# A change to a kernel

A Trainium2 kernel in raw Bass. Each change is traced through the code before it is run; then its result is given, and at the end why.

## The inputs

The reference program's inputs, by name, type and shape:

~~~text
L0_attn_hidden_states: float32 [8, 256, 256]
L0_attn_Wi: float32 [256, 256]
L0_attn_Wf: float32 [256, 256]
L0_attn_Wg: float32 [256, 256]
L0_attn_g_norm_weight: float32 [256]
L0_attn_Wo: float32 [256, 256]
L0_ffn_gate_w: float32 [8, 256]
L0_ffn_router_bias: float32 [8]
L0_ffn_W1: float32 [8, 256, 176]
L0_ffn_W3: float32 [8, 256, 176]
L0_ffn_W2: float32 [8, 176, 256]
L0_ffn_sw1: float32 [352, 256]
L0_ffn_sw3: float32 [352, 256]
L0_ffn_sw2: float32 [256, 352]
L1_attn_Wq: float32 [256, 256]
L1_attn_bq: float32 [256]
L1_attn_Wk: float32 [256, 256]
L1_attn_bk: float32 [256]
L1_attn_Wv: float32 [256, 256]
L1_attn_bv: float32 [256]
L1_attn_Wo: float32 [256, 256]
L1_attn_bo: float32 [256]
L1_ffn_gate_w: float32 [256, 16]
L1_ffn_expert_bias: float32 [16]
L1_ffn_shared_gate_w: float32 [256, 128]
L1_ffn_shared_up_w: float32 [256, 128]
L1_ffn_shared_down_w: float32 [128, 256]
L1_ffn_experts_gate_up: float32 [16, 256, 256]
L1_ffn_experts_down: float32 [16, 128, 256]
~~~

## The kernel

This version passes the check below. Parts that the changes do not touch are left out, as marked.

~~~python
import numpy as np
import concourse.bass as bass
from concourse import mybir
from contextlib import ExitStack
F32 = mybir.dt.float32
F16 = mybir.dt.float16
I32 = mybir.dt.int32
U32 = mybir.dt.uint32
ALU = mybir.AluOpType
ACT = mybir.ActivationFunctionType
AX = mybir.AxisListType
P = 128
# ... lines 13 to 15 left out
KD = D // P
# ... lines 17 to 22 left out
B, S = 8, 256
BT = S // P
T = B * S
NTT = T // P
GT = 4
NG = NTT // GT
GW = GT * P
# ... lines 30 to 64 left out
Q = 32
def macaron_kernel(nc, a, out):
    ctx = ExitStack()
    with ctx:
        def sb(name, shape, dt=F32):
            return ctx.enter_context(nc.sbuf_tensor(name, shape, dt))
        def sem(name):
            return ctx.enter_context(nc.semaphore(name))
        X = sb("X", [P, NTT, D])
        XT = sb("XT", [P, KD, T])
        XN = sb("XN", [P, NTT, ROW])
        Y2 = sb("Y2", [P, NTT, D])
        ident = sb("ident", [P, P])
        ones = sb("ones", [P, P])
# ... lines 79 to 81 left out
        tokens16 = sb("tokens16", [P, NTT], F16)
        tokens = sb("tokens", [P, NTT])
# ... lines 84 to 93 left out
        for n, m in (("f0", MOE0), ("f1", MOE1)):
            w2 = w2_at[:, :].rearrange("p (k e d) -> p k e d", k=len(m.KH), e=m.E)
            LAYERS[n] = dict(
                m=m,
                router=sb(n + "_router", [P, KD, Q]),
# ... lines 99 to 112 left out
        st = sb("st", [P, NTT, 6])
        mv = sb("mv", [P, NTT, 2])
        sd = sb("sd", [P, NTT])
        rs = sb("rs", [P, NTT])
        shift = sb("shift", [P, NTT])
        wts = sb("wts", [P, 2, NTT])
        slots = sb("slots", [P, 2, NTT], I32)
# ... lines 120 to 142 left out
        f_score = c(NTT * MAXE)
# ... lines 144 to 148 left out
        f_all = c(2, NTT * MAXE)
        f_oh = c(2, NTT * MAXE)
# ... lines 151 to 153 left out
        f_top = c(2, NTT)
        f_sum = c(NTT)
        f_slotf = c(2, NTT)
# ... lines 157 to 238 left out
        g_sq = c(2, KD, GW)
        g_gw = [c(GW) for _ in range(KD)]
        g_rows = c(P)
        g_ms = c(NTT)
        g_rms = c(NTT)
# ... lines 244 to 256 left out
        bank = [ctx.enter_context(nc.psum_tensor(f"bank{i}", [P, 512], F32)) for i in range(8)]
# ... lines 258 to 263 left out
        order = [("const", [(ident, a["ident"]), (ones, a["ones"]), (ones16, a["ones16"]),
                            (before16, a["before16"]), (iota, a["iota"]),
                            (tokens16, a["tokens16"]), (spare, a["spare"])])]
        for n in ("f0", "h", "f1", "a"):
# ... lines 268 to 278 left out
            elif n == "h":
# ... lines 280 to 312 left out
        def stage(number, kind, prev):
            nd = BY_DVE[kind]
            copies = 2 * NG
            totals = dict(stats=NTT, aggr=NG, stdev=NG, rstd=NG, xn_dve=NG * nd, xn_act=NG * (GT - nd),
                          xT_psum=copies, xT=copies)
            mixes = kind in LAYERS
            if kind == "a":
                totals |= {k: len(UNITS) for k in ("aggr", "stdev", "rstd")}
# ... lines 321 to 323 left out
            if mixes:
                m = LAYERS[kind]["m"]
                nk, tiles = len(m.KS), m.TILES
                totals |= dict(combined1=NTT, slotted=NG, rl_psum=NG, rl_copied=NG, lg_psum=NG, scored=NG,
                               route=ROUTE_STEPS + 3 * (tiles // 4) + (FIRST_STEPS if m.FIRST else 0), both=NG, carried=NG, pos_psum=NG, listed=1, list_psum=1, experts=1, starts=1,
                               up=NG * nk, silu=NG * nk, hid=NG * nk, down=NTT, shared_added=NTT)
                if prev is None:
# ... lines 331 to 340 left out
            elif kind == "h":
                totals |= {k: KD * NG for k in ("f_psum", "i_psum", "g_psum", "keep", "in_", "si", "sq", "t1",
                                                "scan", "gw", "so", "t")}
                totals |= dict(ms_psum=NG, ms_rows=NG, ms_back=NG, ms=NG, rms=NG, o_psum=NTT)
            else:
                totals |= dict(q_psum=B, q=B * KD, k_psum=B, k=B * KD, v_psum=B, v=B, s_psum=B * KD,
                               f_psum=B * KD, fT=B * KD, o_psum=B, bo=B, exp=B * 2 * HEADS, pm=B * 2 * HEADS)
                totals |= {k: B * HEADS for k in ("mx", "nm", "ri", "pT_psum")}
                totals |= dict(pT0=B * KD, pT1=B * KD)
            got = {k: count(k, n) for k, n in totals.items()}
            got |= {k: [count(f"{k}{q}", n) for q, n in enumerate(each)] for k, each in lists.items()}
            got |= dict(kind=kind, prev=prev, mixes=mixes, nd=nd, x_new=count(f"x_new{number % 2}", NTT))
            return got
        stages, prev = [], None
        kinds = ["f0", "h", "f0", "f1", "a", "f1"]
        for number, kind in enumerate(kinds):
            prev = stage(number, kind, prev)
            stages.append(prev)
        for s, follows in zip(stages, stages[1:] + [None]):
            s["next"] = follows
# ... lines 361 to 366 stand in the diff
            return bank[0][:, P:] if early(s) and g < EARLY else bank[7][:, :]
        TRANSPOSED_AT = {0: 1, 2: 2, 3: 3}
        def ripe(b, c):
            h = 2 * b + c - 6
            return (h // 4, h % 4) if h >= 0 else (-1, 0)
        out_stored = sem("out_stored")
        def normalised(eng, s, g, t):
            nd = s["nd"]
            if t < nd:
                eng.wait_ge(*s["xn_dve"](nd * g + t + 1))
            else:
                eng.wait_ge(*s["xn_act"]((GT - nd) * g + t - nd + 1))
        HELD = {"f0": 2, "f1": 2}
        HELD_UP = {len(MOE0.KS): 11, len(MOE1.KS): 2}
        def down_bank(s, g, half):
            held = g - HELD[s["kind"]]
            if s["kind"] == "f1":
                return bank[((2, 4), (6, 7), (6, 7), (4, 5))[g][half]]
            return bank[(6, 7)[half] if held < 0 or held % 2 == 0 else (4, 5)[half]]
        def gate_bank(g, k, c):
            return bank[2 + (3 * KD * g + KD * k + c) % 4]
        def beside_choice(g):
            return range(max(g - 2, 0), max(g - 1, 0))
        def of_tile(first, j, width):
            return bank[first + j % 2][:, 0:width]
        def turned_half(r):
            return bank[r][:, 0:2 * KD * HALF].rearrange("p (c n) -> p c n", n=HALF)
        def inner_half(r):
            return bank[4 + r][:, 0:3 * HALF].rearrange("p (c n) -> p c n", n=HALF)
        def lists_bank(s):
            return bank[7]
        def first_bank(s):
            return bank[6][:, 0:2 * LAYERS[s["kind"]]["m"].FIRST]
# ... lines 400 to 410 left out
        def _(sp):
# ... lines 412 to 427 left out
            for n, s in enumerate(stages):
                if not s["mixes"]:
                    continue
                tiles = LAYERS[s["kind"]]["m"].TILES
                E = LAYERS[s["kind"]]["m"].E
                if s["prev"] is None:
# ... lines 434 to 448 left out
                def load_rows(j):
# ... lines 450 to 455 left out
                    if j == 0:
                        if s["prev"] is None:
# ... lines 458 to 491 left out
                for j in range(tiles):
# ... lines 493 to 496 left out
                    elif m.PAIRED and j % 2 and j // 2 - 4 >= RESTS:
# ... lines 498 to 508 left out
                if s["prev"] is None:
# ... lines 510 to 517 left out
            for u in range(2 * NG):
                sp.wait_ge(*last["x_new"](2 * (u + 1)))
# ... lines 520 to 522 left out
        def _(pool):
# ... lines 524 to 530 left out
            def in_turn(s, g, t):
                if early(s) and g == 0:
                    pool.wait_ge(*s["prev"]["s_psum"](12 + t))
                elif s["kind"] == "f0":
                    if g in (1, 2) and t == 0:
                        pool.wait_ge(*s["lg_psum"](g + 2))
                    elif g == 3 and t == 0:
                        pool.wait_ge(*s["up"](9))
                    elif g == 3 and t == 2:
                        pool.wait_ge(*s["down"](GT))
                elif t == 2:
                    if g in (1, 2) and not (early(s) and g == 2):
                        pool.wait_ge(*s["lg_psum"](g + 2))
                    elif g == 3:
# ... lines 545 to 548 left out
                tiles = LAYERS[s["kind"]]["m"].TILES
# ... lines 550 to 573 left out
        def _(act):
            act.wait_ge(eps_set, 1)
            act.activation(unused[:, :], epsc[:, :], ACT.Sqrt)
            def stdev(s, g):
                act.wait_ge(*s["aggr"](g + 1))
                act.activation(sd[:, bass.ds(g * GT, GT)], mv[:, bass.ds(g * GT, GT), 1], ACT.Sqrt,
                               bias=epsc[:, :]).then_inc(s["stdev"].sem, 1)
            def normalise(s, g):
                act.wait_ge(*s["shift"](g + 1))
                for i in range(GT * g + s["nd"], GT * (g + 1)):
                    act.activation(XN[:, i, 0:D], X[:, i, :], ACT.Identity, scale=rs[:, i:i + 1],
                                   bias=shift[:, i:i + 1]).then_inc(s["xn_act"].sem, 1)
            def unit_stdev(s, n):
                first, end = UNITS[n]
                act.wait_ge(*s["aggr"](n + 1))
                act.activation(sd[:, first:end], mv[:, first:end, 1], ACT.Sqrt, bias=epsc[:, :]).then_inc(s["stdev"].sem, 1)
# ... lines 590 to 594 left out
            def copy_pair(s, g, h, b):
                act.wait_ge(*s["xT_psum"](2 * g + h + 1))
                at = (GT * g + 2 * h) * P
                act.activation(XT[:, :, at:at + 2 * P], bank[b][:, :].rearrange("p (k n) -> p k n", k=KD),
                               ACT.Copy).then_inc(s["xT"].sem, 1)
            def copy_pairs(s, g, banks):
                copy_pair(s, g, 0, banks[0])
                copy_pair(s, g, 1, banks[1])
            def logits(s, g):
                act.wait_ge(*s["rl_psum"](g + 1))
                act.activation(lgT, logits_bank(s, g)[:, 0:P], ACT.Copy).then_inc(s["rl_copied"].sem, 1)
            def score(s, g):
                E = LAYERS[s["kind"]]["m"].E
                act.wait_ge(*s["lg_psum"](g + 1))
                act.activation(f_score[:, g * GT * E:(g + 1) * GT * E].rearrange("p (t e) -> p t e", e=E),
                               scores_bank(s, g)[:, 0:P].rearrange("p (t q) -> p t q", q=Q)[:, :, 0:E],
                               ACT.Sigmoid).then_inc(s["scored"].sem, 1)
            def mixture(s):
                L = LAYERS[s["kind"]]
                m = L["m"]
                nk = len(m.KS)
                def shared_silu(n):
                    kp = m.KS[n % nk]
                    act.wait_ge(*s["up"](n + 1))
# ... lines 619 to 625 stand in the diff
                    if not (early(s) and g == EARLY):
                        copy_pairs(s, g, (0, 1))
                    if g and nk > 1:
                        shared_silu(2 * g - 2)
                        shared_silu(2 * g - 1)
                    if g == 0 and nk > 1:
                        stdev(s, g + 1)
                    if nk == 1:
                        act.activation(unused[:, :], epsc[:, :], ACT.Sigmoid)
                    logits(s, g)
                    if nk == 1:
                        score(s, g)
                    if g + 1 < NG and not (g == 0 and nk > 1):
                        stdev(s, g + 1)
                    if nk > 1:
                        score(s, g)
                    if g + 1 < NG:
                        normalise(s, g + 1)
                    if nk == 1:
                        for n in beside_choice(g):
# ... lines 646 to 650 left out
                def xT(j):
# ... lines 652 to 654 left out
                    act.activation(xsT[j % places], of_tile(0, j, D).rearrange("p (k n) -> p k n", k=KD),
                                   ACT.Copy).then_inc(s["r_xT"].sem, 1)
# ... lines 657 to 661 left out
                def y(j):
# ... lines 663 to 666 left out
                    act.activation(ys[q], of_tile(6, j, D), ACT.Copy).then_inc(s["r_y"].sem, 1)
                def xT_halves(a):
                    act.wait_ge(*s["r_xT_psum"](a + 2))
                    act.wait_ge(*s["r_up"](a + 2 - places))
                    for r, rows in enumerate(HALVES):
                        act.activation(n_xT[a % places // 2][:, :, rows], turned_half(r), ACT.Copy).then_inc(s["r_xT"].sem, 1)
# ... lines 673 to 679 left out
                def split_pair(a):
# ... lines 681 to 686 left out
                    elif m.LAG == 1:
# ... lines 688 to 690 left out
                def turn_pair(p):
# ... lines 692 to 694 left out
                    for r, rows in enumerate(HALVES):
                        act.activation(p_xT[p % 2][:, :, rows], turned_half(r), ACT.Copy).then_inc(s["r_xT"].sem, 1)
# ... lines 697 to 711 left out
                        xT(j)
                    for j in range(m.FULL):
                        full_tile(j)
                    for a in range(m.FULL, m.TILES, 2):
                        split_pair(a)
                for j in range(m.TILES - m.OUT_LAG, m.TILES):
                    y(j)
                for n in range(HELD_UP[nk], NG * nk):
                    shared_silu(n)
            def recurrence(s):
                def forget(g):
                    for c in range(KD):
                        n = KD * g + c
                        act.wait_ge(*s["f_psum"](n + 1))
                        if g:
                            act.wait_ge(*s["scan"](n - KD + 1))
                        act.activation(g_keep[c], gate_bank(g, 0, c)[:, :], ACT.Sigmoid).then_inc(s["keep"].sem, 1)
                        act.activation(g_in[c], gate_bank(g, 0, c)[:, :], ACT.Sigmoid, scale=-1.0).then_inc(s["in_"].sem, 1)
                def squares(g):
# ... lines 731 to 737 stand in the diff
                        act.activation(g_si[c], gate_bank(g, 1, c)[:, :], ACT.Silu).then_inc(s["si"].sem, 1)
                def gate(g, c):
                    n = KD * g + c
                    act.wait_ge(*s["g_psum"](n + 1))
                    if g >= 2:
                        act.wait_ge(*s["ms_psum"](g - 1))
                    act.activation(g_sq[:, g % 2, c, :], gate_bank(g, 2, c)[:, :], ACT.Square).then_inc(s["sq"].sem, 1)
                    if g:
                        act.wait_ge(*s["t"](n - KD + 1))
                    act.activation(g_gw[c], gate_bank(g, 2, c)[:, :], ACT.Copy, scale=hnorm[:, c:c + 1]).then_inc(s["gw"].sem, 1)
                def output(g):
                    for c in range(KD):
                        n = KD * g + c
                        act.wait_ge(*s["scan"](n + 1))
                        if g:
                            act.wait_ge(*s["t"](n - KD + 1))
# ... lines 754 to 760 stand in the diff
                stdev(s, 0)
                copy_pairs(s, 0, (0, 1))
                for g in range(NG):
                    forget(g)
                    if g == 0:
                        stdev(s, 1)
                    else:
                        squares(g - 1)
                    inputs(g)
                    if g + 1 < NG:
                        copy_pair(s, g + 1, 0, 0)
                    gate(g, 0)
                    if g + 1 < NG:
                        copy_pair(s, g + 1, 1, 0)
                    gate(g, 1)
                    output(g)
                    if g + 2 < NG:
# ... lines 778 to 785 stand in the diff
                    act.wait_ge(*s["q_psum"](b + 1))
                    for c in range(KD):
                        act.activation(qT[:, side, c, :], bank[1][:, c * S:(c + 1) * S], ACT.Identity,
                                       bias=abq[:, c:c + 1]).then_inc(s["q"].sem, 1)
                def keys(b, side):
                    act.wait_ge(*s["k_psum"](b + 1))
                    for c in range(KD):
                        act.activation(kT[:, side, c, :], bank[1][:, c * S:(c + 1) * S], ACT.Identity,
                                       bias=abk[:, c:c + 1]).then_inc(s["k"].sem, 1)
                def exps(b, c):
                    for h in range(2):
                        n = HEADS * b + 2 * c + h
                        act.wait_ge(*s["nm"](n + 1))
                        if after(b, 1) or c:
                            act.wait_ge(*s["pT_psum"](n - 1))
                        for q in range(BT):
                            act.activation(pm[h][:, q, :], bank[2 + h][:, q * S:(q + 1) * S], ACT.Exp,
                                           scale=SCORE_SCALE, bias=nm[h][:, q:q + 1],
                                           accum_out=sm[h][:, q:q + 1]).then_inc(s["exp"].sem, 1)
                def copy_pT(b, c):
# ... lines 806 to 808 left out
                    act.activation(pT[0], bank[4][:, :].rearrange("p (k n) -> p k n", k=2),
                                   ACT.Copy).then_inc(s["pT0"].sem, 1)
                def features(b, c, side):
                    act.wait_ge(*s["f_psum"](KD * b + c + 1))
                    act.activation(fT[:, side, c, :], bank[6][:, c * S:(c + 1) * S], ACT.Copy).then_inc(s["fT"].sem, 1)
                def step(b, side):
                    for c in range(KD):
# ... lines 816 to 836 left out
                        if at == 0 and 0 <= g <= EARLY:
                            stdev(follows, g)
                        if at == 1 and 0 <= g <= EARLY:
                            normalise(follows, g)
# ... lines 841 to 858 left out
            for s in stages:
                if s["mixes"]:
                    mixture(s)
                elif s["kind"] == "h":
# ... lines 863 to 866 left out
        def _(pe):
            loaded(pe, "const")
            def keep_busy(n, b):
                for _ in range(n):
                    pe.transpose(bank[b][:, 0:P], ident[:, :], ident[:, :])
            def transpose_pair(s, g, h, b):
                for t in (2 * h, 2 * h + 1):
                    normalised(pe, s, g, t)
                    for k in range(KD):
                        at = k * 2 * P + t % 2 * P
                        last = pe.transpose(bank[b][:, at:at + P], XN[:, GT * g + t, k * P:(k + 1) * P], ident[:, :])
# ... lines 878 to 883 left out
            def logits(s, g):
                L = LAYERS[s["kind"]]
                pe.wait_ge(*s["xT"](2 * (g + 1)))
                for k in range(KD):
                    for t in range(GT):
                        last = pe.matmul(logits_bank(s, g)[t * Q:(t + 1) * Q, 0:P], L["router"][:, k, :],
# ... lines 890 to 895 left out
            def logits_back(s, g):
                pe.wait_ge(*s["rl_copied"](g + 1))
                if early(s) and g == EARLY:
                    pe.wait_ge(*s["prev"]["x_new"](NTT))
                if g:
                    placed(s, g)
                pe.transpose(scores_bank(s, g)[:, 0:P], lgT, ident[:, :]).then_inc(s["lg_psum"].sem, 1)
# ... lines 903 to 914 left out
            def mixture(s):
# ... lines 916 to 918 left out
                def shared_up(n):
# ... lines 920 to 923 left out
                    for w, b in ((L["s1"], 2), (L["s3"], 4)):
                        for k in range(KD):
                            last = pe.matmul(bank[b + n % 2][0:kp, :], w[:, k, c * P:c * P + kp],
                                             XT[:, k, g * GW:(g + 1) * GW], start=(k == 0), stop=(k == KD - 1))
                    last.then_inc(s["up"].sem, 1)
                def shared_down(g):
# ... lines 930 to 933 left out
                    for h in range(2):
                        if g >= HELD[s["kind"]] + 2:
                            pe.wait_ge(*s["shared_added"](GT * (g - 2) + 2 * (h + 1)))
                        elif nk > 1 and 0 < g < HELD[s["kind"]]:
# ... lines 938 to 942 left out
                                                 L["s2"][0:kp, c, :], start=(c == 0), stop=(c == nk - 1))
                            last.then_inc(s["down"].sem, 1)
                def tile_lists():
                    pe.wait_ge(*s["listed"](1))
                    placed(s, NG)
                    if nk == 1:
                        pe.wait_ge(*s["shared_added"](2 * GT))
                    last = pe.matmul(lists_bank(s)[:, 0:3 * HALF], ones[:, :], f_diag[:, :, :].rearrange("p c j -> p (c j)"),
                                     start=True, stop=True)
                    last.then_inc(s["list_psum"].sem, 1)
                def first_lists():
                    pe.wait_ge(*s["first_listed"](1))
                    pe.matmul(first_bank(s), ones[:, :], f_diag1[:, :, 0:m.FIRST].rearrange("p c j -> p (c j)"),
                              start=True, stop=True, skip_group_check=True).then_inc(s["first_psum"].sem, 1)
                for g in range(EARLY if early(s) else 0, NG):
                    if not (early(s) and g == EARLY):
                        transpose_pairs(s, g, (0, 1))
                    if g and nk > 1:
                        shared_up(2 * g - 1)
                        if g > 1:
# ... lines 963 to 968 stand in the diff
                            logits_back(s, g)
                        loaded(pe, s["kind"] + "_shared")
                    if nk > 1:
                        shared_up(2 * g)
                    if nk > 1 and g == 0:
                        positions(s, g)
                    else:
                        logits_back(s, g)
                    if nk == 1:
                        if g == 1:
                            pe.wait_ge(*s["prev"]["shared_added"](NTT))
                        if early(s) or g in (1, 2):
                            shared_up(g - 2 if early(s) else g - 1)
                        elif g == NG - 1:
                            shared_down(0)
                        if m.FIRST and g == NG - 1:
                            first_lists()
                        positions(s, g)
                if nk > 1:
# ... lines 988 to 996 left out
                else:
                    if early(s):
# ... lines 999 to 1001 left out
                def xT(j):
# ... lines 1003 to 1006 left out
                    for k in range(KD):
                        last = pe.transpose(of_tile(0, j, D)[:, k * P:(k + 1) * P], xs[:, q, k * P:(k + 1) * P], ident[:, :])
# ... lines 1009 to 1021 left out
                def xT_halves(a):
# ... lines 1023 to 1025 left out
                    for i in range(2):
                        for k in range(KD):
                            for r, rows in enumerate(HALVES):
                                last = pe.transpose(turned_half(r)[:, 2 * i + k, :],
                                                    xs[rows, (a + i) % R, k * P:(k + 1) * P], ident[rows, rows])
                    last.then_inc(s["r_xT_psum"].sem, 2)
                def hid_halves(a):
                    pe.wait_ge(*s["r_hid"](a + 2))
                    pe.wait_ge(*s["r_hT"](a))
                    for i in range(2):
                        for r, rows in enumerate(HALVES):
                            last = pe.transpose(bank[4 + r][:, i * HALF:(i + 1) * HALF], hh[(a + i) % places][rows, 0:P],
                                                ident[rows, rows])
                    last.then_inc(s["r_hT_psum"].sem, 2)
                def up(j):
# ... lines 1041 to 1043 left out
                    elif nk == 1:
# ... lines 1045 to 1050 left out
                def hid(j):
# ... lines 1052 to 1054 left out
                    for k, kp in enumerate(m.KH):
                        last = pe.transpose(of_tile(4, j, 2 * P)[0:kp, k * P:(k + 1) * P],
                                            hh[j % places][:, k * kp:(k + 1) * kp], ident[:, :])
                    last.then_inc(s["r_hT_psum"].sem, 1)
                def down(j):
# ... lines 1060 to 1062 left out
                    elif j == 1 and m.FIRST:
# ... lines 1064 to 1108 left out
                def turn_pair(p):
# ... lines 1110 to 1113 left out
                    for i in range(2):
                        for k in range(KD):
                            for r, rows in enumerate(HALVES):
                                last = pe.transpose(turned_half(r)[:, 2 * i + k, :],
                                                    xs[rows, (2 * p + i) % R, k * P:(k + 1) * P], ident[rows, rows])
# ... lines 1119 to 1129 left out
                def hid_pair(p):
# ... lines 1131 to 1133 left out
                    for c in range(3):
                        for r, rows in enumerate(HALVES):
                            last = pe.transpose(inner_half(r)[:, c, :], p_h[rows, p % 2, c * P:(c + 1) * P], ident[rows, rows])
# ... lines 1137 to 1200 left out
            def recurrence(s):
                loaded(pe, "h")
                released = [s["in_"], s["in_"], s["si"], s["si"], s["gw"], s["gw"]]
# ... lines 1204 to 1214 left out
                    pe.wait_ge(*s["xT"](2 * g + h))
                    transpose_pair(s, g, h, 0)
                def project(g):
                    pe.wait_ge(*s["xT"](2 * (g + 1)))
                    product(g, 0, 0)
                    product(g, 0, 1)
                    if g:
                        squares(g - 1)
                    else:
                        pe.wait_ge(*s["prev"]["shared_added"](NTT))
                    product(g, 1, 0)
                    product(g, 1, 1)
                    if g:
                        squares_back(g - 1)
                    if g + 1 < NG:
                        next_pair(g + 1, 0)
                    product(g, 2, 0)
                    if g + 1 < NG:
                        next_pair(g + 1, 1)
# ... lines 1234 to 1249 stand in the diff
                        i = GT * g + t
                        if i >= 2:
                            pe.wait_ge(*s["x_new"](i - 1))
                        for c in range(KD):
                            last = pe.matmul(bank[6 + t % 2][:, 0:D], g_t[:, g % 2, c, t * P:(t + 1) * P], hw["wo"][:, c, :],
                                             start=(c == 0), stop=(c == KD - 1))
                        last.then_inc(s["o_psum"].sem, 1)
                transpose_pair(s, 0, 0, 0)
                transpose_pair(s, 0, 1, 1)
                for g in range(NG):
# ... lines 1260 to 1270 stand in the diff
                def project(b, w, psum):
                    for c in range(KD):
                        for k in range(KD):
                            last = pe.matmul(bank[1][:, c * S:(c + 1) * S], aw[w][:, k, c * P:(c + 1) * P],
                                             XT[:, k, b * S:(b + 1) * S], start=(k == 0), stop=(k == KD - 1))
                    last.then_inc(psum.sem, 1)
                def queries(b):
                    pe.wait_ge(*s["xT"](b + 1))
                    if after(b, 1):
                        pe.wait_ge(*s["k"](KD * b))
                    project(b, "wq", s["q_psum"])
                def keys(b):
                    pe.wait_ge(*s["q"](KD * (b + 1)))
                    g, at = ripe(b - 1, 1)
                    if at == 3 and 0 <= g < EARLY:
                        pe.wait_ge(*follows["xT"](2 * (g + 1)))
                    project(b, "wk", s["k_psum"])
                def values(b, side):
                    pe.wait_ge(*s["xT"](b + 1))
                    if after(b, 1):
                        pe.wait_ge(*s["v"](b))
                    if after(b, 3):
                        pe.wait_ge(*s["x_new"](BT * (b - 2)))
                    for t in range(BT):
                        for k in range(KD):
                            last = pe.matmul(bank[7][:, t * D:(t + 1) * D], XT[:, k, (BT * b + t) * P:(BT * b + t + 1) * P],
                                             aw["wv"][:, k, :], start=(k == 0), stop=(k == KD - 1))
                    last.then_inc(s["v_psum"].sem, 1)
                def scores(b, c, side):
                    if c == 0:
                        pe.wait_ge(*s["k"](KD * (b + 1)))
                    if b == 0 and c == 0:
                        pe.wait_ge(*s["prev"]["shared_added"](NTT))
                    if after(b, 1) or c:
                        pe.wait_ge(*s["exp"](BT * (HEADS * b + 2 * c)))
                    for q in range(BT):
                        for h in range(2):
                            r = slice(h * HD, (h + 1) * HD)
                            last = pe.matmul(bank[2 + h][:, q * S:(q + 1) * S], qT[r, side, c, q * P:(q + 1) * P],
                                             kT[r, side, c, :], start=True, stop=True)
                    last.then_inc(s["s_psum"].sem, 1)
                def transpose_weights(b, c):
                    for h in range(2):
# ... lines 1314 to 1317 left out
                        for k in range(BT):
                            for q in range(BT):
                                last = pe.transpose(bank[4 + h][:, k * S + q * P:k * S + (q + 1) * P],
                                                    pm[h][:, q, k * P:(k + 1) * P], ident[:, :])
                        last.then_inc(s["pT_psum"].sem, 1)
                def features(b, c, side):
# ... lines 1324 to 1329 left out
                    for k in range(BT):
                        for h in range(2):
                            at = (2 * c + h) * HD
                            last = pe.matmul(bank[6][h * HD:(h + 1) * HD, c * S:(c + 1) * S], vv[:, side, k, at:at + HD],
                                             pT[h][:, k, :], start=(k == 0), stop=(k == BT - 1))
                    last.then_inc(s["f_psum"].sem, 1)
                def project_out(b, side):
# ... lines 1337 to 1339 left out
                    else:
                        pe.wait_ge(*s["x_new"](BT * b))
                    for t in range(BT):
                        for c in range(KD):
                            last = pe.matmul(bank[7][:, t * D:(t + 1) * D], fT[:, side, c, t * P:(t + 1) * P],
                                             aw["wo"][:, c, :], start=(c == 0), stop=(c == KD - 1))
                    last.then_inc(s["o_psum"].sem, 1)
# ... lines 1347 to 1385 left out
                keep_busy(20, 0)
                pe.wait_ge(*s["prev"]["shared_added"](GT * (NG - 1)))
# ... lines 1388 to 1394 left out
            for s in stages:
                if s["mixes"]:
                    mixture(s)
                elif s["kind"] == "h":
# ... lines 1399 to 1402 left out
        def _(dve):
# ... lines 1404 to 1421 left out
            def combine(s, g):
                late = 2 if s["next"] and s["next"]["kind"] == "f1" else 1
                if g == late and s["kind"] == "f0":
                    for held in range(max(HELD[s["kind"]], 0 if s["next"] and s["next"]["kind"] == "h" else NG - 1), NG):
# ... lines 1426 to 1429 left out
            def combine_pair(s, u):
# ... lines 1431 to 1434 left out
                for i in (2 * u, 2 * u + 1):
                    dve.wait_ge(*s["combined1"](i + 1))
                    dve.scalar_tensor_tensor(X[:, i, :], Y2[:, i, :], wts[:, 1, i:i + 1], X[:, i, :],
                                             ALU.mult, ALU.add).then_inc(s["x_new"].sem, 1)
            def taken(s, g):
                if s["prev"] is None:
                    dve.wait_ge(x_in[g], 16)
                else:
                    if s["prev"]["mixes"]:
                        combine(s["prev"], g)
                    dve.wait_ge(*s["prev"]["x_new"](GT * (g + 1)))
# ... lines 1446 to 1448 left out
            def moments(s, g):
                statistics(s, GT * g, GT * (g + 1))
                aggregate(s, g)
# ... lines 1452 to 1462 left out
            def unit_scales(s, n):
                span = slice(*UNITS[n])
                dve.wait_ge(*s["stdev"](n + 1))
# ... lines 1466 to 1469 left out
            def scales(s, g):
                span = slice(GT * g, GT * (g + 1))
                dve.wait_ge(*s["stdev"](g + 1))
                dve.reciprocal(rs[:, span], sd[:, span]).then_inc(s["rstd"].sem, 1)
                dve.wait_ge(*s["rstd"](g + 1))
                dve.scalar_tensor_tensor(shift[:, span], mv[:, span, 0], -1.0, rs[:, span],
                                         ALU.mult, ALU.mult).then_inc(s["shift"].sem, 1)
            def normalise(s, g):
                for i in range(GT * g, GT * g + s["nd"]):
                    dve.tensor_scalar(XN[:, i, 0:D], X[:, i, :], mv[:, i, 0:1], rs[:, i:i + 1],
                                      ALU.subtract, ALU.mult).then_inc(s["xn_dve"].sem, 1)
            def scale_all(s, g):
                span = slice(GT * g, GT * (g + 1))
                dve.wait_ge(*s["stdev"](g + 1))
                dve.reciprocal(rs[:, span], sd[:, span]).then_inc(s["rstd"].sem, 1)
                dve.wait_ge(*s["rstd"](g + 1))
                normalise(s, g)
            def routing(s):
# ... lines 1488 to 1527 left out
                                          ALU.add).then_inc(s["both"].sem, 1)
# ... lines 1529 to 1544 left out
                def first_lists():
# ... lines 1546 to 1550 left out
                    chain(dve.tensor_tensor_scan(f_cum[:, 0, 1:E + 1], ones[:, 0:E], full, 0.0, ALU.mult, ALU.add))
# ... lines 1552 to 1561 left out
                    dve.tensor_tensor(f_diag1, ident[:, 0:m.FIRST].unsqueeze(1).broadcast_to((P, 2, m.FIRST)),
# ... lines 1563 to 1570 left out
                def tile_lists():
                    if s["prev"] is None:
# ... lines 1573 to 1579 left out
                    chain(dve.tensor_tensor_scan(f_cum[:, 1, 1:E + 1], ones[:, 0:E], full, float(m.FIRST), ALU.mult, ALU.add))
# ... lines 1581 to 1584 left out
                    chain(dve.tensor_tensor_scan(f_bound[:, 2, 1:E + 1], ones[:, 0:E], rest, float(2 * m.FULL), ALU.mult, ALU.add))
# ... lines 1586 to 1599 left out
                    dve.tensor_tensor(f_diag, ident[:, 0:HALF].unsqueeze(1).broadcast_to((P, 3, HALF)),
# ... lines 1601 to 1638 left out
                def weights():
                    tall, every = f_top, by_choice(f_all, 0, NTT)
                    score = f_score[:, 0:NTT * E].rearrange("p (t e) -> p t e", e=E)
                    chain(dve.tensor_tensor(every, by_choice(f_oh, 0, NTT),
                                            score.unsqueeze(1).broadcast_to((P, 2, NTT, E)), ALU.mult))
# ... lines 1644 to 1650 left out
                    chain(dve.scalar_tensor_tensor(wts[:, :, :], tall, 0.5, f_sum.unsqueeze(1).broadcast_to((P, 2, NTT)),
                                                   ALU.mult, ALU.mult))
                def shared_hidden(first, end):
                    for n in range(first, end):
                        g, c = n // nk, n % nk
                        kp = m.KS[c]
                        dve.wait_ge(*s["silu"](n + 1))
                        if n >= HTS:
                            dve.wait_ge(*s["down"](GT * ((n - HTS) // nk + 1)))
                        dve.tensor_tensor(f_HT[0:kp, n % HTS, :], f_sg[n % 2][0:kp, :], bank[4 + n % 2][0:kp, :],
                                          ALU.mult).then_inc(s["hid"].sem, 1)
                return dict(steps=steps, choose=choose, place=place, tile_lists=tile_lists, copy_lists=copy_lists,
                            weights=weights, lanes=lanes, dest=dest, shared_hidden=shared_hidden, limits=limits, first_lists=first_lists,
                            copy_first=copy_first)
            ahead = {}
            def mixture(s):
                L = LAYERS[s["kind"]]
                m = L["m"]
                nk, NT = len(m.KS), m.TILES
                r = ahead["routing"] if early(s) else routing(s)
                steps, choose, place, tile_lists, copy_lists = (r[k] for k in ("steps", "choose", "place", "tile_lists", "copy_lists"))
                weights, lanes, dest, shared_hidden = (r[k] for k in ("weights", "lanes", "dest", "shared_hidden"))
                limits, first_lists, copy_first = r["limits"], r["first_lists"], r["copy_first"]
                def arrive(g):
                    taken(s, g)
                    moments(s, g)
# ... lines 1677 to 1683 stand in the diff
                    finish(0)
                if nk > 1:
                    for g in range(NG):
                        if g:
                            choose(g - 1)
                        if g + 1 < NG:
                            arrive(g + 1)
                        if g == 1:
                            place(g - 1)
                        if g:
                            shared_hidden(2 * g - 2, 2 * g)
                        if g > 1:
                            place(g - 1)
                        if g + 1 < NG:
                            finish(g + 1)
                    choose(NG - 1)
                    shared_hidden(2 * NG - 2, 2 * NG)
                else:
                    for g in range(EARLY if early(s) else 0, NG):
                        if g + 1 < NG:
# ... lines 1704 to 1743 left out
                def hidT_halves(a):
                    dve.wait_ge(*s["r_hT_psum"](a + 2))
                    dve.wait_ge(*s["r_down"](a + 2 - places))
                    for r, rows in enumerate(HALVES):
                        dve.tensor_copy(n_hT[a % places // 2][:, :, rows],
                                        bank[4 + r][:, 0:2 * HALF].rearrange("p (t n) -> p t n", n=HALF)
                                        ).then_inc(s["r_hT"].sem, 1)
                def full_tile(j):
# ... lines 1752 to 1760 left out
                    elif j % 4 == 1 and (j > 1 or nk > 1):
# ... lines 1762 to 1810 left out
                if s["kind"] == "f1":
                    for g in range(HELD["f1"], NG if s["next"] is None else NG - 1):
                        shared_add(s, g)
                elif s["next"]["kind"] != "h":
# ... lines 1815 to 1817 left out
            def recurrence(s):
                def front(g):
                    for c in range(KD):
                        n = KD * g + c
                        dve.wait_ge(*s["si"](n + 1))
# ... lines 1823 to 1837 left out
                def output_scales(g):
                    span = slice(GT * g, GT * (g + 1))
                    dve.wait_ge(*s["ms"](g + 1))
                    dve.reciprocal(g_rms[:, span], g_ms[:, span]).then_inc(s["rms"].sem, 1)
                    dve.wait_ge(*s["rms"](g + 1))
                def add_out(s, g):
                    for i in range(GT * g, GT * (g + 1)):
                        dve.wait_ge(*s["o_psum"](i + 1))
                        dve.scalar_tensor_tensor(X[:, i, :], bank[6 + i % 2][:, 0:D], g_rms[:, i:i + 1], X[:, i, :],
                                                 ALU.mult, ALU.add).then_inc(s["x_new"].sem, 1)
                for g in range(2):
                    taken(s, g)
                    moments(s, g)
                    scale_all(s, g)
                for g in range(NG):
                    front(g)
                    if g + 2 < NG:
                        taken(s, g + 2)
                        moments(s, g + 2)
                    if g >= 2:
                        output_scales(g - 2)
                        add_out(s, g - 2)
# ... lines 1860 to 1868 stand in the diff
                r = ahead["routing"] = routing(follows)
                def values(b, side):
                    dve.wait_ge(*s["v_psum"](b + 1))
                    if after(b, 2):
                        dve.wait_ge(*s["f_psum"](KD * (b - 1)))
                    dve.tensor_tensor(vv[:, side], bank[7][:, :].rearrange("p (t d) -> p t d", t=BT),
                                      abv[:, :].unsqueeze(1).broadcast_to((P, BT, D)), ALU.add).then_inc(s["v"].sem, 1)
                def maxima(b, c):
                    dve.wait_ge(*s["s_psum"](KD * b + c + 1))
                    for h in range(2):
                        n = HEADS * b + 2 * c + h
                        dve.tensor_reduce(mx[h], bank[2 + h][:, :].rearrange("p (q n) -> p q n", q=BT),
                                          AX.X, ALU.max).then_inc(s["mx"].sem, 1)
                        dve.wait_ge(*s["mx"](n + 1))
                        dve.tensor_scalar(nm[h], mx[h], -SCORE_SCALE, None, ALU.mult).then_inc(s["nm"].sem, 1)
                def copy_pT(b, c):
                    dve.wait_ge(*s["pT_psum"](HEADS * b + 2 * c + 2))
                    if after(b, 1) or c:
                        dve.wait_ge(*s["f_psum"](KD * b + c))
                    dve.tensor_copy(pT[1], bank[5][:, :].rearrange("p (k n) -> p k n", k=2)).then_inc(s["pT1"].sem, 1)
# ... lines 1889 to 1897 left out
                def add_out(b):
                    dve.wait_ge(*s["o_psum"](b + 1))
                    dve.wait_ge(*s["bo"](b + 1))
                    for t in range(BT):
                        x = X[:, BT * b + t, :]
                        dve.tensor_tensor(x, bank[7][:, t * D:(t + 1) * D], x, ALU.add).then_inc(s["x_new"].sem, 1)
                def step(b, side):
                    for c in range(KD):
                        if b < B:
                            maxima(b, c)
                        if c == 0 and b >= 2:
                            add_out(b - 2)
# ... lines 1910 to 1913 left out
                        if c == 0 and b >= 3 and b % 2 and g <= EARLY:
                            dve.wait_ge(*s["x_new"](GT * (g + 1)))
                            statistics(follows, GT * g + 2, GT * (g + 1))
                            aggregate(follows, g)
                        elif c == 0 and b > 2 and g + 1 <= EARLY:
                            dve.wait_ge(*s["x_new"](GT * (g + 1) + 2))
# ... lines 1920 to 1924 left out
                        if at == 1 and 0 <= g <= EARLY:
                            scales(follows, g)
# ... lines 1927 to 1930 left out
                        if c == 0 and b in (1, 2):
                            dve.wait_ge(*s["prev"]["x_new"](GT * (b + 2)))
                            statistics(s, *UNITS[b + 3])
                            unit(s, b + 3)
                            if b == 2:
                                dve.wait_ge(*s["x_new"](2))
                                statistics(follows, 0, 2)
                        if 2 * b + c < NG:
                            combine_pair(s["prev"], NG + 2 * b + c)
# ... lines 1940 to 1943 left out
                    if b == B:
                        add_out(b - 1)
                def arrive(n):
                    first, end = UNITS[n]
                    dve.wait_ge(*s["prev"]["shared_added"](GT * (first // GT + 1)))
                    combine_pair(s["prev"], n)
                    dve.wait_ge(*s["prev"]["x_new"](end))
# ... lines 1951 to 1954 left out
                shared_add(s["prev"], NG - 1)
# ... lines 1956 to 1961 left out
                dve.wait_ge(*s["prev"]["shared_added"](NTT))
# ... lines 1963 to 1965 left out
            for s in stages:
                if s["mixes"]:
                    mixture(s)
                elif s["kind"] == "h":
# ... lines 1970 to 1974 left out
def constants():
    k = np.arange(P)
    return {
        "ident": np.eye(P, dtype=np.float32),
        "ones": np.ones((P, P), np.float32),
        "ones16": np.ones((P, P), np.float16),
        "before16": (k[:, None] < k[None, :]).astype(np.float16),
        "iota": np.broadcast_to(k.astype(np.float32), (P, P)).copy(),
        "tokens16": (1 + k[:, None] + P * np.arange(NTT)[None, :]).astype(np.float16),
# ... lines 1984 to 2029 left out
~~~

## The check

Each version is built for the chip and then run in the instruction-level simulator with its race detector on. The run must end, and the outputs must be finite and agree with the reference within bounds. A version can fail by a data race, a semaphore race, a deadlock, NaN or inf, wrong values, a read of memory that it has not written, or a refusal by the build. The simulator fills memory that was never written with NaN and refuses most reads of bytes that still belong to an earlier tile.

## Change 1, to the kernel above

~~~diff
--- before.py
+++ after.py
@@ -361,6 +361,10 @@
         EARLY = 2
         def early(s):
             return s["prev"] is not None and s["prev"]["kind"] == "a"
+        def behind_recurrence(s):
+            return s["prev"] is not None and s["prev"]["kind"] == "h"
+        def squares_bank(g):
+            return bank[2] if g == NG - 1 else bank[1]
         def logits_bank(s, g):
             return bank[0 if early(s) and g < EARLY else 6]
         def scores_bank(s, g):
@@ -619,7 +623,7 @@
                     if n >= 2:
                         act.wait_ge(*s["hid"](n - 1))
                     act.activation(f_sg[n % 2][0:kp, :], bank[2 + n % 2][0:kp, :], ACT.Silu).then_inc(s["silu"].sem, 1)
-                if not early(s):
+                if not early(s) and not behind_recurrence(s):
                     stdev(s, 0)
                     normalise(s, 0)
                 for g in range(EARLY if early(s) else 0, NG):
@@ -731,7 +735,7 @@
                     act.wait_ge(*s["ms_psum"](g + 1))
                     if g:
                         act.wait_ge(*s["ms_back"](g))
-                    act.activation(g_rows, bank[1][:, 0:P], ACT.Copy).then_inc(s["ms_rows"].sem, 1)
+                    act.activation(g_rows, squares_bank(g)[:, 0:P], ACT.Copy).then_inc(s["ms_rows"].sem, 1)
                 def inputs(g):
                     for c in range(KD):
                         act.wait_ge(*s["i_psum"](KD * g + c + 1))
@@ -754,7 +758,7 @@
                         act.activation(g_so[c], g_o[c], ACT.Silu).then_inc(s["so"].sem, 1)
                 def mean_squares(g):
                     act.wait_ge(*s["ms_back"](g + 1))
-                    act.activation(g_ms[:, GT * g:GT * (g + 1)], bank[1][:, P:2 * P].rearrange("p (t q) -> p t q", q=Q)[:, :, 0],
+                    act.activation(g_ms[:, GT * g:GT * (g + 1)], squares_bank(g)[:, P:2 * P].rearrange("p (t q) -> p t q", q=Q)[:, :, 0],
                                    ACT.Sqrt, scale=1.0 / D, bias=epsc[:, :]).then_inc(s["ms"].sem, 1)
                 act.activation(unused[:, :], epsc[:, :], ACT.Sqrt)
                 loaded(act, "h")
@@ -778,8 +782,10 @@
                         stdev(s, g + 2)
                     if g:
                         mean_squares(g - 1)
+                stdev(s["next"], 0)
                 squares(NG - 1)
                 mean_squares(NG - 1)
+                normalise(s["next"], 0)
             def attention(s):
                 follows = s["next"]
                 def queries(b, side):
@@ -963,6 +969,8 @@
                             positions(s, g - 1)
                     if g == 0:
                         loaded(pe, s["kind"] + "_router")
+                        if behind_recurrence(s):
+                            pe.wait_ge(*s["prev"]["x_new"](NTT))
                     logits(s, g)
                     if g == 0:
                         if nk > 1:
@@ -1234,16 +1242,18 @@
                     product(g, 2, 1)
                 def squares(g):
                     pe.wait_ge(*s["sq"](KD * (g + 1)))
-                    if g:
+                    if g == NG - 1:
+                        pe.wait_ge(*s["si"](KD * NG))
+                    elif g:
                         pe.wait_ge(*s["ms"](g))
                     for c in range(KD):
                         for t in range(GT):
-                            last = pe.matmul(bank[1][t * Q:(t + 1) * Q, 0:P], ones[:, 0:Q], g_sq[:, g % 2, c, t * P:(t + 1) * P],
+                            last = pe.matmul(squares_bank(g)[t * Q:(t + 1) * Q, 0:P], ones[:, 0:Q], g_sq[:, g % 2, c, t * P:(t + 1) * P],
                                              start=(c == 0), stop=(c == KD - 1))
                     last.then_inc(s["ms_psum"].sem, 1)
                 def squares_back(g):
                     pe.wait_ge(*s["ms_rows"](g + 1))
-                    pe.transpose(bank[1][:, P:2 * P], g_rows, ident[:, :]).then_inc(s["ms_back"].sem, 1)
+                    pe.transpose(squares_bank(g)[:, P:2 * P], g_rows, ident[:, :]).then_inc(s["ms_back"].sem, 1)
                 def project_out(g):
                     pe.wait_ge(*s["t"](KD * (g + 1)))
                     for t in range(GT):
@@ -1260,11 +1270,10 @@
                     project(g)
                     if g >= 2:
                         project_out(g - 2)
+                squares(NG - 1)
                 project_out(NG - 2)
-                squares(NG - 1)
                 squares_back(NG - 1)
                 project_out(NG - 1)
-                keep_busy(24, 0)
             def attention(s):
                 follows = s["next"]
                 loaded(pe, "a")
@@ -1677,7 +1686,7 @@
                 def finish(g):
                     scales(s, g)
                     normalise(s, g)
-                if not early(s):
+                if not early(s) and not behind_recurrence(s):
                     arrive(0)
                     if s["prev"] is None:
                         constants()
@@ -1860,9 +1869,15 @@
                     back(g)
                     if g + 2 < NG:
                         scale_all(s, g + 2)
-                for g in (NG - 2, NG - 1):
-                    output_scales(g)
-                    add_out(s, g)
+                    if g == NG - 2:
+                        taken(s["next"], 0)
+                        moments(s["next"], 0)
+                output_scales(NG - 2)
+                add_out(s, NG - 2)
+                scales(s["next"], 0)
+                normalise(s["next"], 0)
+                output_scales(NG - 1)
+                add_out(s, NG - 1)
             def attention(s):
                 loaded(dve, "a")
                 follows = s["next"]
~~~

### Trace

1. Hunks, in order.
- New helpers: `behind_recurrence(s)`, and `squares_bank(g)`, which gives bank 2 for g=3 and bank 1 otherwise (`NG` = 16/4 = 4).
- ACT mixture: `stdev(s, 0)`/`normalise(s, 0)` are skipped behind "h".
- ACT recurrence: `g_rows` and `g_ms` read `squares_bank(g)`. After the loop, `stdev(next, 0)` is added before `squares(3)` and `normalise(next, 0)` after `mean_squares(3)`.
- PE mixture: at g=0 a wait on prev `x_new(16)` before `logits`.
- PE recurrence: g=3 squares wait on `si(8)` instead of `ms(3)`. `squares(3)` moves ahead of `project_out(2)`, and `keep_busy(24, 0)` is removed.
- DVE mixture: `arrive(0)`/`finish(0)` are skipped behind "h".
- DVE recurrence: `taken`/`moments` of next at the end of trip g=2; `scales`/`normalise` of next between `add_out(2)` and `add_out(3)`.

2. Which stages are involved? `kinds = ["f0","h","f0","f1","a","f1"]`: the only "h" is number 1, its next is f0 number 2. `behind_recurrence` is true only there. Each of the four removed calls has exactly one replacement, on the same engine. The trailing `finish(0)` in the DVE mixture is indented with `arrive(0)`, so it is skipped too and does not run twice. `s["next"]` is set in the zip loop before any engine body.

3. Is bank 2 free for `squares(3)`? `KD` = 2 (512 columns viewed as k=KD by 256). `gate_bank(3,k,c)` = 2+(18+2k+c)%4: k=0 gives banks 4,5; k=1 gives 2,3; k=2 gives 4,5. Bank 2 therefore holds the input product c=0 of g=3. Its reader is `act.activation(g_si[c], gate_bank(g, 1, c)...)`, increment si; for c=0 that is si(7). PE waits `si(KD * NG)` = si(8). The passing code's `released` list names `s["si"]` for the k=1 pair, so no later reader of that bank is assumed there either. No product follows g=3 in the stage. Bank 2 is free.

4. Do the writes and reads in bank 2 stay ordered? The matmuls cover quadrants t*32 for t=0..3, columns 0:128, c=0 with start and c=1 without. Each quadrant gets its own start, then one accumulation, with no foreign start between them. ACT `squares(3)` waits ms_psum(4) and copies to `g_rows`. It also waits ms_back(3), so the earlier transpose has read `g_rows`. PE `squares_back(3)` waits ms_rows(4) and writes columns 128:256. ACT `mean_squares(3)` waits ms_back(4). While these run, ACT's gate reads are in banks 4 and 5 and output in 6/7. There is no same-bank pair of engines.

5. What did the dropped `ms(3)` wait protect? It kept bank 1 from being overwritten before `mean_squares(2)`. The next bank 1 writer is now PE `transpose_pairs(s, 0, (0, 1))` of f0, pair 1. It waits on `normalised` for tiles 2 and 3. If DVE made them, DVE has passed `output_scales(2)`, which waits ms(3). If ACT made them, they come after `mean_squares(2)` on ACT, and through shift(1) also after DVE. Both routes order the write after the read.

6. Bank 0 without `keep_busy`: its last reader is ACT `copy_pair(3, 1, 0)`, xT(8), on which PE `project(3)` waits. Closed.

7. Bank 6 and bank 7: `project_out(3)` writes `bank[6 + t % 2]`, read by DVE `add_out(3)`. f0's `logits_bank` is bank 6. The new wait on h `x_new(16)` comes after all 16 reads. `scores_bank` is bank 7, written after this. Shared up n=0 writes banks 2 and 4: x_new(16) implies DVE passed ms(4), so `mean_squares(3)` finished with bank 2. PE `project_out(3)` waited t(8), hence the gw reads of banks 4 and 5 are over. Bank 3 was released by si(8).

8. Is data for the early moments final? DVE trip g=2: `add_out(s, 0)` gives x_new 1..4, then `back(2)`, then `taken(next, 0)`. Prev h does not mix, so no `combine` runs; it waits h `x_new(4)`. `X` tiles 0..3 are complete and no later h line writes them. `mv[0:4]` was read by ACT `stdev(h, 0)`, and DVE waited for that in `scale_all(h, 0)`.

9. Do shared counters mix? h `aggr` increments: two before the loop and one each at g=0 and g=1, so 4 before next's first at g=2. h `stdev`: 0 and 1 early, 2 and 3 at trips 0 and 1, all before the added one on ACT. h `rstd` reaches 4 at DVE trip 1. `xn_dve` of h is complete there too. Each counter still has one incrementing engine in stage order. `x_new` has separate names by parity.

10. Buffers written early: ACT writes `sd[0:4]` after aggr(1) of next, which on DVE follows the old reciprocal. DVE writes `rs`, `shift` after stdev(1). `XN` tiles 0..3: h's transposes were waited for by ACT through xT_psum, and DVE is behind later ACT counts such as si. ACT `normalise(next, 0)` waits shift(1) of next, so rs and shift are ready. These are separate `sb` allocations; the g_ scratch is not touched.

11. Deadlock? Tail orders. ACT: stdev(next,0) [aggr, from DVE trip 2], squares(3) [PE squares(3)], mean_squares(3) [PE squares_back(3)], normalise. PE: squares(3) [sq(8), si(8)], project_out(2) [t(6), x_new up to 10], squares_back(3), project_out(3) [t(8), x_new up to 14]. DVE: output_scales(2) [ms(3), at the end of ACT trip 3], add_out(2) [o_psum 9..12], scales(next,0) [ACT stdev], normalise, output_scales(3) [ms(4)], add_out(3).
For i=11 PE needs x_new(10), which DVE gives from o_psum(10). For i=14 it needs x_new(13), given by add_out(3) from o_psum(13) and ms(4). ms(4) needs only squares_back(3), already issued before. No cycle.

12. Next stage: f0 ACT trip 0 does `copy_pairs`, then `stdev(s, 1)` on aggr(2), from DVE `arrive(1)` at trip 0, after h x_new(8). PE's x_new(16) wait needs only h's tail. DVE then reaches `finish(1)` without needing logits. No cycle.

13. Weighing: no fault was found. The riskiest access is `squares(3)` in bank 2 and its later reuse; it is closed by `pe.wait_ge(*s["si"](KD * NG))` and by the wait on prev `x_new(NTT)`. Residual risk lies in the omitted bodies of `front`, `back`, `transpose_pairs` and `count`. The forecast is a pass.

Verdict before the run: it passes the check (chance of passing: 88 in 100).

### Result

The version passed the check. It also gave the right result on a Trainium2 chip.

## Why change 1 passed

A near version failed with a data race:

~~~text
PsumBankConflict: PSUM bank conflict (core 0): PE WRITE(bank6) and the earlier DVE READ(bank6) both use PSUM bank 6, partitions 0-31, and nothing orders them: the earlier instruction is DVE instruction #468 and engine PE is only synchronized with DVE instructions through #467.
[cut]
~~~

From that version to this one:

~~~diff
--- before.py
+++ after.py
@@ -970,4 +970,6 @@
                     if g == 0:
                         loaded(pe, s["kind"] + "_router")
+                        if behind_recurrence(s):
+                            pe.wait_ge(*s["prev"]["x_new"](NTT))
                     logits(s, g)
                     if g == 0:
~~~

The easiest place to break is bank 6 at the border between the recurrence and the following f0. `project_out(3)` alternates `bank[6 + t % 2]`, so DVE `add_out(3)` reads bank 6 for tiles 12 and 14. The next stage's `logits` at g=0 also writes bank 6, because `logits_bank` gives 6 when the stage is not early. The change moved the next stage's tile 0 to 3 normalisation ahead of `add_out(s, NG - 1)`, so the data chain into `logits` no longer passes behind that add.

Without the new wait, PE's last tie to these adds is `pe.wait_ge(*s["x_new"](i - 1))` at i=15, that is x_new(14), which covers tiles 0 to 13. Tile 14's add, the last read of bank 6, is left open. The near version's message fits exactly: the DVE READ of bank 6 is #468, and PE is synchronized only through #467. The tiles behind those ids are likely 14 and 13.

`pe.wait_ge(*s["prev"]["x_new"](NTT))` waits for all 16 adds, so it also covers tile 15's read of bank 7 before `logits_back`. The rule, that two engines on one bank and quadrant must be ordered, is in the message and on the Trainium skill's PSUM page.

The trace in hindsight. Step 7 decided it: it pairs `add_out(3)`'s reads of bank 6 with f0's `logits_bank` and closes them with x_new(16). The near run confirms that this line is needed. Step 11 had already counted PE's earlier limit, x_new up to 14.

Step 4 is false where it gives ACT "output in 6/7": ACT's `output` reads `g_o[c]`, while banks 6 and 7 are written by PE `project_out` and read by DVE `add_out`.

Step 3's lack of a later bank 2 reader leaned on `released` and the left-out body of `front`. Step 7's freeing of banks 4 and 5 through t(8) leaned on the left-out `back`. The pass settles both, and the deadlock question, for this build in the simulator; the chip run gave the right result.

To carry over. When the next stage's first normalisation is moved ahead of the last residual adds, check that the next stage's first PSUM writes still wait for every add that reads those banks, since the old data chain may have been the only ordering.
